# A change to a kernel

A Trainium2 kernel in Tile for eight cores. Each change is traced through the code before it is run; then its result is given, and at the end why.

## The inputs

From the reference program:

~~~python
kernel_name = 'mk_vit_tower_cls_d1_tok_img1024_r4_2f946e'
~~~

The reference program's inputs, by name, type and shape, before any split over the cores:

~~~text
x: bfloat16 [64, 3, 96, 96]
cls_tok: bfloat16 [1, 1, 256]
L0_tok_W: bfloat16 [768, 256]
L0_tok_b: bfloat16 [256]
L0_attn_norm1_w: bfloat16 [256]
L0_attn_norm1_b: bfloat16 [256]
L0_attn_wq: bfloat16 [256, 256]
L0_attn_bq: bfloat16 [256]
L0_attn_wk: bfloat16 [256, 256]
L0_attn_bk: bfloat16 [256]
L0_attn_wv: bfloat16 [256, 256]
L0_attn_bv: bfloat16 [256]
L0_attn_wg: bfloat16 [256, 256]
L0_attn_bg: bfloat16 [256]
L0_attn_wo: bfloat16 [256, 256]
L0_attn_bo: bfloat16 [256]
L0_attn_gn_w: bfloat16 [256]
L0_attn_gn_b: bfloat16 [256]
L0_attn_norm2_w: bfloat16 [256]
L0_attn_norm2_b: bfloat16 [256]
L0_attn_w_in: bfloat16 [256, 1364]
L0_attn_b_in: bfloat16 [1364]
L0_attn_w_out: bfloat16 [682, 256]
L0_attn_b_out: bfloat16 [256]
L0_ffn_gate_w: bfloat16 [64, 256]
L0_ffn_gate_bias: bfloat16 [64]
L0_ffn_eg_w: bfloat16 [64, 128, 256]
L0_ffn_eu_w: bfloat16 [64, 128, 256]
L0_ffn_ed_w: bfloat16 [64, 256, 128]
L0_ffn_sg_w: bfloat16 [256, 256]
L0_ffn_su_w: bfloat16 [256, 256]
L0_ffn_sd_w: bfloat16 [256, 256]
~~~

## The kernel

This version passes the check below. Parts that the changes do not touch are left out, as marked.

~~~python
import numpy as np
from concourse import bass, mybir
BF, F16, F32 = mybir.dt.bfloat16, mybir.dt.float16, mybir.dt.float32
ACT = mybir.ActivationFunctionType
ALU = mybir.AluOpType
AX = mybir.AxisListType
EPS = 1e-5
TILES = [(0, 111), (112, 111), (224, 74)]
FCH = [(j * 128, min(128, 682 - j * 128)) for j in range(6)]
T = 298
def input_shard_spec():
    ax = ("core_a", "core_b", "hbm")
    return {"x": (ax, None, None, None), "L0_ffn_eg_w": (ax, None, None), "L0_ffn_eu_w": (ax, None, None),
            "L0_ffn_ed_w": (ax, None, None)}
def _consts():
    import ml_dtypes
    ident = np.eye(128, dtype=np.float32)
    gamma = 1.0 - 2.0 ** (-5.0 - np.arange(16))
    tok = np.arange(111)
    img, pos = tok // 37, tok % 37
    diff = pos[None, :] - pos[:, None]
    ok = (img[None, :] == img[:, None]) & (diff >= 0)
    D = np.zeros((128, 4, 2, 2, 111), np.float32)
# ... lines 24 to 54 left out
def kernel(tc, ins, outs):
    nc = tc.nc
    out = outs[0]
    C = {k: nc.inline_tensor(v, name="cst_" + k) for k, v in _consts().items()}
    w = {k.replace("L0_attn_", "").replace("L0_ffn_", "").replace("L0_", ""): v for k, v in ins.items()}
    from contextlib import ExitStack
    ENG = mybir.EngineType
    I32 = mybir.dt.int32
    with ExitStack() as es:
        cp = es.enter_context(tc.tile_pool(name="const", bufs=1))
        sp = es.enter_context(tc.tile_pool(name="work", bufs=1))
        dp = es.enter_context(tc.tile_pool(name="dram", bufs=1, space=bass.MemoryType.DRAM))
        def load(eng, shape, src, name, dt=BF):
            t = cp.tile(shape, dt, name=name)
            eng.dma_start(out=t[:], in_=src)
            return t
        epst = cp.tile([128, 2], F32, name="epst")
        nc.vector.memset(epst[:, 0:1], EPS)
        nc.vector.memset(epst[:, 1:2], EPS * EPS)
        zero = cp.tile([128, 256], BF, name="zero")
        nc.vector.memset(zero[:], 0.0)
        xs = cp.tile([96, 3, 8, 96], BF, name="xs", tag="xs")
        xv = w["x"].rearrange("b c (g py) w -> c b g (py w)", py=8)
        blob = cp.tile([128, 698], BF, name="blob")
        tokw = cp.tile([128, 6, 256], BF, name="tokw")
        tv = w["tok_W"].rearrange("(k p) e -> p k e", p=128)
        for c in range(3):
            nc.sync.dma_start(out=xs[:, c].rearrange("p py w -> p (py w)"), in_=xv[c])
            if c == 0:
                nc.sync.dma_start(out=blob[:, 0:698], in_=C["blob"][:, :])
        nc.sync.dma_start(out=tokw[:], in_=tv)
        identb, identh = blob[:, 0:128], blob[:, 128:256].bitcast(F16)
        lists, ind = blob[0:64, 256:386], blob[0:2, 386:498]
        slotrow, iot, par = blob[0:1, 498:562], blob[0:64, 562:692].bitcast(F32), blob[:, 692:696].bitcast(F32)
        clsb = cp.tile([2, 256], BF, name="clsb")
        nc.sync.dma_start(out=clsb[0:1, :], in_=w["cls_tok"].rearrange("a b e -> (a b) e"))
        nc.sync.dma_start(out=clsb[1:2, :], in_=w["tok_b"][None, :])
        vecs = [cp.tile([32, 128], BF, name=f"vecs{a}") for a in range(2)]
        for t in vecs:
            nc.gpsimd.memset(t[:], 0.0)
        VI = {}
# ... lines 96 to 110 left out
        rows = cp.tile([1, 3, 256], BF, name="rows")
        W = {}
        wen = cp.tile([128, 8, 3, 256], BF, name="wen", tag="big")
        def load_experts(a, b):
            nc.sync.dma_start(out=wen[:, a:b, 0, :], in_=w["eg_w"][a:b].rearrange("l i h -> i l h"))
            nc.sync.dma_start(out=wen[:, a:b, 1, :], in_=w["eu_w"][a:b].rearrange("l i h -> i l h"))
            nc.sync.dma_start(out=wen[:, a:b, 2, :], in_=w["ed_w"][a:b].rearrange("l (p k) i -> p l (k i)", k=2))
        W["wv"] = load(nc.sync, [128, 2, 256], w["wv"].rearrange("(k p) e -> p k e", p=128), "wv")
        load_experts(0, 2)
        for k in ["wq", "wk", "wg"]:
            W[k] = load(nc.sync, [128, 2, 256], w[k].rearrange("(k p) e -> p k e", p=128), k)
        nc.sync.dma_start(out=rows[:, 0, :], in_=w["bv"][None, :])
        load_experts(2, 4)
        Dm = load(nc.sync, [128, 4, 444], C["D"][:, :].rearrange("p (r f) -> p r f", r=4), "Dm", F16)
        load_experts(4, 8)
        W["wo"] = load(nc.sync, [128, 2, 256], w["wo"].rearrange("(k p) e -> p k e", p=128), "wo")
        nc.sync.dma_start(out=rows[:, 1, :], in_=w["bo"][None, :])
        w_in = load(nc.sync, [128, 2, 1364], w["w_in"].rearrange("(k p) e -> p k e", p=128), "w_in")
        w_out = cp.tile([128, 6, 256], BF, name="w_out")
        nc.sync.dma_start(out=w_out[:, 0:5, :], in_=w["w_out"][0:640, :].rearrange("(k p) e -> p k e", p=128))
        nc.sync.dma_start(out=w_out[0:42, 5, :], in_=w["w_out"][640:682, :])
        nc.sync.dma_start(out=rows[:, 2, :], in_=w["b_out"][None, :])
        gw = load(nc.sync, [64, 256], w["gate_w"][:, :], "gw")
        gbias = cp.tile([128, 64], BF, name="gbias")
        nc.sync.dma_start(out=gbias[:], in_=w["gate_bias"][None, :].broadcast_to([128, 64]))
        wsn = cp.tile([128, 2, 3, 256], BF, name="wsn")
        nc.sync.dma_start(out=wsn[:, :, 0, :], in_=w["sg_w"].rearrange("(c p) h -> p c h", p=128))
        nc.sync.dma_start(out=wsn[:, :, 1, :], in_=w["su_w"].rearrange("(c p) h -> p c h", p=128))
        for c in range(2):
            nc.sync.dma_start(out=wsn[:, c, 2, :].rearrange("p (k i) -> p k i", k=2),
                              in_=w["sd_w"][:, c * 128:c * 128 + 128].rearrange("(p k) i -> p k i", k=2))
        tri = load(nc.sync, [128, 160], C["tri"][:, :], "tri", F16)
        pinned = cp.tile([1, 1], F32, name="pinned")
        onesr = cp.tile([1, 128], BF, name="onesr")
        nc.gpsimd.memset(onesr[:], 1.0)
        def pin(func, dep):
            nc.scalar.activation(pinned[:], dep, func, bias=epst[0:1, 0:1], scale=0.0)
        pin(ACT.Sqrt, epst[0:1, 0:1])
        V = lambda k, j=0: vec[VI[k] // 32][:, VI[k] % 32 + j:VI[k] % 32 + j + 1]
        with tc.tile_pool(name="psA", bufs=2, space=bass.MemoryType.PSUM) as ps, \
                tc.tile_pool(name="psS", bufs=1, space=bass.MemoryType.PSUM) as psS, \
                tc.tile_pool(name="wk", bufs=2) as wk:
            def padded(name, width=T):
                t = sp.tile([128, 2, width], F16, name=name)
                nc.gpsimd.memset(t[:, :, 111:112], 0.0)
                nc.gpsimd.memset(t[:, :, 223:224], 0.0)
                return t
            pT = sp.tile([128, 6, 8, 37], BF, name="pT")
            nc.vector.memset(pT[:, :, :, 0:1], 0.0)
            xnT, x2T, xT = padded("xnT"), padded("x2T"), padded("xT")
            sTp = [cp.tile([128, 4, 462], F16, name="sT0"), sp.tile([128, 4, 462], F16, name="sT1")]
            for t in sTp:
                nc.gpsimd.memset(t[:, :, 444:462], 0.0)
            comb = sp.tile([128, 3, 64], F16, name="comb")
            nc.gpsimd.memset(comb[:], 0.0)
            onec = cp.tile([128, 1], F16, name="onec")
            nc.gpsimd.memset(onec[:], 1.0)
            c64 = cp.tile([128, 64], F16, name="c64")
            nc.gpsimd.memset(c64[:], 64.0)
            ones64 = cp.tile([64, 64], BF, name="ones64")
            nc.gpsimd.memset(ones64[:], 1.0)
            combT = sp.tile([64, 336], F16, name="combT")
            nc.gpsimd.memset(combT[:, T:], 0.0)
            lst = sp.tile([1, 72], I32, name="lst")
            nc.gpsimd.memset(lst[:], 0)
            wsT = sp.tile([128, 2, 6, 128], BF, name="wsT")
            weT = sp.tile([128, 8, 6, 128], BF, name="weT")
            wall = dp.tile([4, 8, 2, 128, 768], BF, name="wall")
            mvs = [sp.tile([128, 3, 2], F32, name=f"mv{i}") for i in range(2)]
# ... lines 180 to 182 left out
            def rsqrt(dst, src, tmp):
                nc.vector.tensor_scalar(dst.bitcast(I32), src.bitcast(I32), -0.5, float(0x5F3759DF), op0=ALU.mult, op1=ALU.add)
                for _ in range(2):
                    nc.vector.scalar_tensor_tensor(tmp, dst, -0.5, dst, op0=ALU.mult, op1=ALU.mult)
                    nc.vector.tensor_tensor(tmp, tmp, src, op=ALU.mult)
                    nc.vector.scalar_tensor_tensor(dst, tmp, 1.5, dst, op0=ALU.add, op1=ALU.mult)
            def prep_out(wp, dst, e1):
                e1(dst[:, 0:4], wp[:, 0:4])
                e1(dst[:, 4:6].rearrange("p a f -> p (a f)").rearrange("p (h k) -> p k h", k=2), wp[:, 4:6])
            def prep_in(src, tag):
                wp = (psS if tag[0] == "S" else ps).tile([128, 6, 128], BF, tag=tag, name="wp")
                sv = src.rearrange("p a f -> p (a f)")
                for b in range(6):
                    nc.tensor.transpose(wp[:, b, :], sv[:, b * 128:b * 128 + 128], identb[:])
                return wp
            def prep(src, dst, tag, e1):
                prep_out(prep_in(src, tag), dst, e1)
# ... lines 200 to 203 left out
            def send(pc):
                cc.remote_dma_broadcast_einops(wall[pc], weT[:, 2 * pc:2 * pc + 2].rearrange("p l a f -> p l (a f)"),
                                               remote_sem=recv, repeat="R p l f -> S R l p f")
            def tr2(z, n):
                tp = [ps.tile([128, 112], F16, tag="AB"[ch], name="p" + "AB"[ch]) for ch in range(2)]
                for ch in range(2):
                    nc.tensor.transpose(tp[ch][:, :n], z[:n, ch * 128:(ch + 1) * 128], identh[0:n, 0:n])
                return tp
            def warm(k):
                for _ in range(k):
                    nc.tensor.matmul(dummy[:], zero[:, 0:128], zero[:], start=True, stop=True)
            def warm2(k):
                for j in range(k):
                    d = ps.tile([128, 256], F32, tag="AB"[j % 2], name="p" + "AB"[j % 2])
                    nc.tensor.matmul(d[:], zero[:, 0:128], zero[:], start=True, stop=True)
            def affine(tp, n, t0, dst, kw, kb):
                nc.scalar.activation(dst[:, 0, t0:t0 + n], tp[0][:, :n], ACT.Identity, bias=V(kb, 0), scale=V(kw, 0))
                nc.vector.tensor_scalar(dst[:, 1, t0:t0 + n], tp[1][:, :n], V(kw, 1), V(kb, 1), op0=ALU.mult, op1=ALU.add)
            def vec_prep(a):
                vps = ps.tile([128, 32], BF, tag="A", name="pA")
                nc.tensor.transpose(vps[:], vecs[a][:], identb[0:32, 0:32])
                vec[a] = cp.tile([128, 32], F32, name=f"vec{a}")
                vc(vec[a][:], vps[:])
            man = es2.enter_context(tc.manual_schedule(engines={ENG.PE, ENG.DVE, ENG.Activation, ENG.Pool}))
            dummy = psS.tile([128, 256], F32, tag="S3", name="dummy")
            warm(11)
            xr = sp.tile([96, 3, 6, 8, 16], BF, name="xr")
            hp = [psS.tile([128, 256], F32, tag=f"S{i}", name=f"hp{i}") for i in range(3)]
            pv = pT[:].rearrange("p k b t -> p k (b t)")
            h = [sp.tile([128, 256], F32, name=f"h{i}") for i in range(3)]
            x0 = [sp.tile([128, 256], F32, name=f"x0{i}") for i in range(3)]
            def patch_in(c):
                vc(xr[:, c], xs[:, c].rearrange("p py (gw px) -> p gw py px", px=16))
                pp = ps.tile([128, 6, 96], BF, tag="A", name="pA")
                for g in range(6):
                    nc.tensor.transpose(pp[:, g, :], xr[:, c, g].rearrange("p py px -> p (py px)"), identb[0:96, 0:96])
                return pp
            def patch_out(c, pp):
                for half in range(2):
                    dst = pT[:, c * 2 + half, :, 1:37].rearrange("p b (gh gw) -> p gw b gh", gw=6)
                    src = pp[:].rearrange("p gw (b gh ph) -> p ph gw b gh", b=8, gh=6)[:, half]
                    (vc if c == 1 else ac)(dst, src)
            def embed(i, kc):
                t0, n = TILES[i]
                nc.tensor.matmul(hp[i][:n], pv[:, kc, i * 111:i * 111 + n], tokw[:, kc, :], start=kc == 0, stop=False)
# ... lines 249 to 259 left out
            wvc = cp.tile([128, 2, 256], F16, name="wvc")
            mwv = cp.tile([128, 32], F32, name="mwv")
            bvc = cp.tile([1, 256], F16, name="bvc")
            mbv = cp.tile([1, 16], F32, name="mbv")
            wv3 = W["wv"][:].rearrange("p k (h d) -> p (k h) d", d=16)
            bv3 = rows[:, 0, :].rearrange("p (h d) -> p h d", d=16)
            nc.vector.tensor_reduce(mwv[:], wv3, AX.X, ALU.add)
            nc.vector.scalar_tensor_tensor(wvc[:].rearrange("p k (h d) -> p (k h) d", d=16), mwv[:].unsqueeze(2).broadcast_to([128, 32, 16]),
                                           -1.0 / 16, wv3, op0=ALU.mult, op1=ALU.add)
            rsx = [sp.tile([128, 1], F32, name=f"rsx{i}") for i in range(3)]
            mv1, zs, rz = [], [], []
            for i, (t0, n) in enumerate(TILES):
# ... lines 272 to 274 left out
                st = wk.tile([128, 6], F32, tag="st")
                mv = sp.tile([128, 2], F32, name=f"mvx{i}")
                r2 = sp.tile([128, 1], F32, name=f"rsz{i}")
# ... lines 278 to 283 left out
            def ln1z(i):
                n = TILES[i][1]
                nc.vector.reciprocal(rz[i][:n], rz[i][:n])
                z = wk.tile([128, 256], F16, tag="z", name="z")
                nc.vector.tensor_scalar(z[:n], hp[i][:n], mv1[i][:n, 0:1], rz[i][:n], op0=ALU.subtract, op1=ALU.mult)
                return tr2(z, n)
            dummy = psS.tile([128, 256], F32, tag="S3", name="dummy1")
            vec_prep(0)
            bkm = cp.tile([128, 2], F32, name="bkm")
            bkm0 = cp.tile([128, 2], F32, name="bkm0")
# ... lines 294 to 313 left out
            def x0f(i):
                n = TILES[i][1]
                nc.gpsimd.tensor_scalar(x0[i][:n], h[i][:n], mv1[i][:n, 0:1], rsx[i][:n], op0=ALU.subtract, op1=ALU.mult)
            x0f(0)
            qT = sp.tile([128, 2, T], F16, name="qT")
            kT = [sp.tile([128, 2, T], F16, name=f"kT{j}") for j in range(2)]
            gate = sp.tile([128, 2, T], F16, name="gate")
            gatew = sp.tile([128, 2, T], F16, name="gatew")
            gateb = sp.tile([128, 2, T], F16, name="gateb")
            def pr(wm, ch, tag):
                p = ps.tile([128, T], F32, tag=tag, name="p" + tag)
                for k in range(2):
                    nc.tensor.matmul(p[:], W[wm][:, k, ch * 128:ch * 128 + 128], xnT[:, k, :], start=k == 0, stop=k == 1)
                return p
            def vproj(i, tag, e):
                t0, n = TILES[i]
                vp = ps.tile([128, 256], F32, tag=tag, name="p" + tag)
                for k in range(2):
                    nc.tensor.matmul(vp[:n], xnT[:, k, t0:t0 + n], wvc[:, k, :], start=k == 0, stop=False)
                nc.tensor.matmul(vp[:n], onesr[:, :n], bvc[:], start=False, stop=True)
                v = sp.tile([128, 256], F16, name=f"v{i}")
                e(v[:n], vp[:n])
                return v
# ... lines 337 to 346 left out
            nc.vector.tensor_reduce(mbv[:], bv3, AX.X, ALU.add)
            nc.vector.scalar_tensor_tensor(bvc[:].rearrange("p (h d) -> p h d", d=16), mbv[:].unsqueeze(2).broadcast_to([1, 16, 16]),
                                           -1.0 / 16, bv3, op0=ALU.mult, op1=ALU.add)
            prep_out(wp1, weT[:, 1], ac)
# ... lines 351 to 369 left out
            gb32 = cp.tile([128, 64], F32, name="gb32")
# ... lines 371 to 375 left out
            def scores(i, rows):
                t0, n = TILES[i]
                for r in rows:
                    t = psS.tile([128, 4, 111], F32, tag=f"S{r}", name="sps")
                    for ch in range(2):
                        for j in range(2):
                            nc.tensor.matmul(t[:n, ch * 2 + j, :n], kT[j][r * 32:r * 32 + 32, ch, t0:t0 + n],
                                             qT[r * 32:r * 32 + 32, ch, t0:t0 + n], start=True, stop=True)
                    sps[i, r] = t
            q3 = lambda a, n: a.rearrange("p (a q) -> p a q", a=4)[:, :, :n]
            def raw(i, r):
                n = TILES[i][1]
                t = wk.tile([128, 444], F16, tag="raw", name="raw")
                ac(q3(t[:n], n), sps[i, r][:n, :, :n])
                raws[i, r] = t
            def mask(i, r):
                n = TILES[i][1]
                src = q3(raws[i, r][:n], n) if r % 2 else sps[i, r][:n, :, :n]
                nc.vector.tensor_tensor(q3(sTp[i % 2][:n, r, 0:444], n), src, q3(Dm[:n, r, :], n), op=ALU.mult)
            def av(i):
                n = TILES[i][1]
                rp = rps[i] = ps.tile([128, 256], F32, tag="B", name="pB")
                for hd in range(16):
                    ch, r, j = hd // 8, (hd % 8) // 2, hd % 2
                    c0 = (ch * 2 + j) * 111
                    nc.tensor.matmul(rp[:, hd * 16:hd * 16 + 16], sTp[i % 2][:n, r, c0:c0 + 128], vs[i][:n, hd * 16:hd * 16 + 16],
                                     start=True, stop=True)
                sq = sqs[i] = wk.tile([128, 256], F32, tag="sq", name="sq")
                nc.scalar.activation(sq[:n], rp[:n], ACT.Square, scale=0.25)
            def proj0(i):
                t0, n = TILES[i]
                ap_ = aps[i] = ps.tile([128, 256], F32, tag="A", name="pA")
                for ch in range(2):
                    nc.tensor.matmul(ap_[:n], gateb[:, ch, t0:t0 + n], W["wo"][:, ch, :], start=ch == 0, stop=False)
                nc.tensor.matmul(ap_[:n], onesr[:, :n], rows[:, 1, :], start=False, stop=False)
            def red(i):
                n = TILES[i][1]
                var = vars_[i] = wk.tile([128, 16], F32, tag="var", name="var")
                nc.vector.tensor_reduce(var[:n], sqs[i][:n].rearrange("p (h d) -> p h d", d=16), AX.X, ALU.add)
                nc.scalar.activation(var[:n], var[:n], ACT.Sqrt, bias=epst[:n, 0:1])
            def gnm(i):
                n = TILES[i][1]
                var = vars_[i]
                nc.vector.reciprocal(var[:n], var[:n])
                gn = gns[i] = wk.tile([128, 256], F16, tag="z", name="gn")
                nc.vector.tensor_tensor(gn[:n].rearrange("p (h d) -> p h d", d=16), rps[i][:n].rearrange("p (h d) -> p h d", d=16),
                                        var[:n].unsqueeze(2).broadcast_to([n, 16, 16]), op=ALU.mult)
                tps[i] = tr2(gn, n)
            def mTf(i):
                t0, n = TILES[i]
                mT = wk.tile([128, 2, 111], F16, tag="mT")
                for ch in range(2):
                    nc.vector.tensor_tensor(mT[:, ch, :n], tps[i][ch][:, :n], gatew[:, ch, t0:t0 + n], op=ALU.mult)
                ap_ = aps[i]
                for ch in range(2):
                    nc.tensor.matmul(ap_[:n], mT[:, ch, :n], W["wo"][:, ch, :], start=False, stop=ch == 1)
            def ln2a(i):
                n = TILES[i][1]
                x1 = x1s[i] = wk.tile([128, 256], F32, tag="x1", name="x1")
                nc.vector.tensor_tensor(x1[:n], aps[i][:n], x0[i][:n], op=ALU.add)
                rr[i] = sp.tile([128, 256], F32, name=f"r1{i}")
                nc.gpsimd.tensor_tensor(rr[i][:n], x1[:n], h[i][:n], op=ALU.add)
                hi[i] = sp.tile([128, 256], F16, name=f"hi{i}")
                lo[i] = sp.tile([128, 256], F16, name=f"lo{i}")
                nc.gpsimd.tensor_copy(hi[i][:n], rr[i][:n])
                nc.gpsimd.tensor_tensor(lo[i][:n], rr[i][:n], hi[i][:n], op=ALU.subtract)
                st = wk.tile([128, 6], F32, tag="st")
                mv = wk.tile([128, 2], F32, tag="mv")
                rs = wk.tile([128, 1], F32, tag="rs")
# ... lines 445 to 450 left out
            def ln2z(i, mv, rs):
                t0, n = TILES[i]
                rq = wk.tile([128, 1], F32, tag="rq", name="rq")
                nc.vector.reciprocal(rq[:n], rs[:n])
                z = wk.tile([128, 256], F16, tag="z2", name="z2")
                if i == 2:
                    nc.vector.tensor_scalar(z[:n], x1s[i][:n], mv[:n, 0:1], rq[:n], op0=ALU.subtract, op1=ALU.mult)
                else:
                    nm = wk.tile([128, 1], F32, tag="nm")
                    nc.vector.scalar_tensor_tensor(nm[:n], mv[:n, 0:1], -1.0, rq[:n], op0=ALU.mult, op1=ALU.mult)
                    nc.scalar.activation(z[:n], x1s[i][:n], ACT.Identity, bias=nm[:n], scale=rq[:n])
                return z
            def ln2t(i, z):
                tps[i] = tr2(z, TILES[i][1])
            def ln2c(i):
                t0, n = TILES[i]
                affine(tps[i], n, t0, x2T, "norm2_w", "norm2_b")
# ... lines 468 to 523 left out
            yp = [psS.tile([128, 256], F32, tag=f"S{i}", name=f"y{i}") for i in range(3)]
            def res(i):
                t0, n = TILES[i]
                nc.tensor.matmul(yp[i][:n], onesr[:, :n], rows[:, 2, :], start=True, stop=False, skip_group_check=True)
                for part in (hi, lo):
                    nc.tensor.matmul(yp[i][:n], identh[0:n, 0:n], part[i][:n], start=False, stop=False, skip_group_check=True)
# ... lines 530 to 540 left out
            gT = cp.tile([128, 2, 64], BF, name="gT")
            def ffn_down(j, f):
                fn = FCH[j][1]
                for i, (t0, n) in enumerate(TILES):
                    nc.tensor.matmul(yp[i][:n], f[:fn, t0:t0 + n], w_out[:fn, j, :], start=False, stop=j == 5, skip_group_check=True)
            fl = None
            for j, (f0, fn) in enumerate(FCH):
                up = ps.tile([128, T], F32, tag="A", name="pA")
                gp = ps.tile([128, T], F32, tag="B", name="pB")
# ... lines 550 to 553 left out
                s = wk.tile([128, T], F16, tag="s")
                nc.scalar.activation(s[:fn], up[:fn], ACT.Silu, bias=V("bu", j)[:fn])
                f = wk.tile([128, T], F16, tag="f")
# ... lines 557 to 559 left out
                if j == 1:
                    gps = psS.tile([128, 2, 64], BF, tag="S3", name="gps")
# ... lines 562 to 568 left out
            lp = psS.tile([128, 3, 64], F32, tag="S3", name="lp")
            nc.vector.memset(lp[:], 0.0)
            mv3 = [sp.tile([128, 2], F32, name=f"mvy{i}") for i in range(3)]
            rs3 = [sp.tile([128, 1], F32, name=f"rsy{i}") for i in range(3)]
            def ln3s(i):
                n = TILES[i][1]
                st = wk.tile([128, 6], F32, tag="st", name="st")
                nc.vector.bn_stats(st[:n], yp[i][:n])
                nc.vector.bn_aggr(mv3[i][:n], st[:n])
                nc.scalar.activation(rs3[i][:n], mv3[i][:n, 1:2], ACT.Sqrt, bias=epst[:n, 0:1])
            zt = [None] * 3
            def ln3z(i):
                n = TILES[i][1]
                rq = wk.tile([128, 1], F32, tag="rq", name="rq")
                nc.vector.reciprocal(rq[:n], rs3[i][:n])
                z = zt[i] = sp.tile([128, 256], F16, name=f"zt{i}")
                if i > 0:
                    nc.vector.tensor_scalar(z[:n], yp[i][:n], mv3[i][:n, 0:1], rq[:n], op0=ALU.subtract, op1=ALU.mult)
                else:
                    nm = wk.tile([128, 1], F32, tag="nm", name="nm")
                    nc.vector.scalar_tensor_tensor(nm[:n], mv3[i][:n, 0:1], -1.0, rq[:n], op0=ALU.mult, op1=ALU.mult)
                    nc.scalar.activation(z[:n], yp[i][:n], ACT.Identity, bias=nm[:n], scale=rq[:n])
                return z
            def ln3t(i, tp):
                t0, n = TILES[i]
                for ch in range(2):
                    vc(xT[:, ch, t0:t0 + n], tp[ch][:, :n])
                for ch in range(2):
                    nc.tensor.matmul(lp[:n, i, :], xT[:, ch, t0:t0 + n], gT[:, ch, :], start=ch == 0, stop=ch == 1)
            sc = sp.tile([128, 3, 64], F32, name="sc")
            gs = sp.tile([128, 3, 8], F32, name="gs")
            m8 = sp.tile([128, 3, 8], F32, name="m8")
            t8 = sp.tile([128, 3, 8], F32, name="t8")
            cw = sp.tile([128, 3, 64], F16, name="cw")
            e8 = lambda a: a.rearrange("p (g e) -> p g e", e=8)
            def route(i):
                nc.vector.scalar_tensor_tensor(sc[:, i], sc[:, i], 0.5, gb32[:], op0=ALU.mult, op1=ALU.add)
                nc.vector.tensor_reduce(gs[:, i], e8(sc[:, i]), AX.X, ALU.max)
            def route2(i):
                nc.vector.scalar_tensor_tensor(e8(sc[:, i]), gs[:, i].unsqueeze(2).broadcast_to([128, 8, 8]), m8[:, i, 3:4], e8(sc[:, i]),
                                               op0=ALU.is_ge, op1=ALU.mult)
            def tanh(i):
                nc.scalar.activation(sc[:, i], lp[:, i], ACT.Tanh, scale=0.5)
            def gu(wg):
                gp = ps.tile([128, T], F32, tag="A", name="pA")
                up = ps.tile([128, T], F32, tag="B", name="pB")
                for k in range(2):
                    nc.tensor.matmul(gp[:], wg(k), xT[:, k, 0:T], start=k == 0, stop=k == 1)
                for k in range(2):
                    nc.tensor.matmul(up[:], wg(2 + k), xT[:, k, 0:T], start=k == 0, stop=k == 1)
                s = wk.tile([128, T], F16, tag="s", name="s")
                nc.scalar.activation(s[:], gp[:], ACT.Silu)
                return s, up
            def down(m, wd, last=False):
                for i, (t0, n) in enumerate(TILES):
                    nc.tensor.matmul(yp[i][:n], m[:, t0:t0 + n], wd, start=False, stop=last, skip_group_check=True)
            def mx(i):
                nc.vector.max(m8[:, i], gs[:, i])
            def top(i):
                nc.vector.max(t8[:, i], sc[:, i])
            def sel(i):
                nc.vector.tensor_scalar(cw[:, i], sc[:, i], t8[:, i, 5:6], None, op0=ALU.is_ge)
            ln3s(0)
            ln3s(1)
            z0 = ln3z(0)
            ln3s(2)
            pin(ACT.Silu, rs3[2][0:1, 0:1])
            tp0 = tr2(z0, TILES[0][1])
            tp1 = tr2(ln3z(1), TILES[1][1])
            ln3t(0, tp0)
            tanh(0)
            z2 = ln3z(2)
            tp2 = tr2(z2, TILES[2][1])
            ln3t(1, tp1)
            tanh(1)
            route(0)
            ln3t(2, tp2)
            tanh(2)
            ms = []
            for c in range(2):
                s, up = gu(lambda b, c=c: wsT[:, c, b, :])
                upc = wk.tile([128, T], F32, tag="upc", name="upc")
                ac(upc[:], up[:])
                m = wk.tile([128, T], F16, tag="ms", name="ms")
                nc.gpsimd.tensor_tensor(m[:], upc[:], s[:], op=ALU.mult)
                ms.append(m)
            def shared(c):
                down(ms[c], wsT[:, c, 4:6, :].rearrange("p a f -> p (a f)"))
            route(1)
            mx(0)
            mx(1)
            route2(0)
            route(2)
            route2(1)
            mx(2)
            top(0)
            top(1)
            route2(2)
            sel(0)
            sel(1)
            top(2)
            sm = sp.tile([128, 3], F32, name="sm")
            nc.vector.tensor_reduce(sm[:, 0:2], t8[:, 0:2, 0:6], AX.X, ALU.add)
            sel(2)
            nc.vector.tensor_reduce(sm[:, 2:3], t8[:, 2, 0:6], AX.X, ALU.add)
            dummy = psS.tile([128, 256], F32, tag="S3", name="dummy4")
            warm(2)
            vk = psS.tile([64, 68], F32, tag="S3", name="vk")
            nc.tensor.matmul(vk[:, 0:64], onesr[:, 0:64], slotrow, start=True, stop=False)
            for i, (t0, n) in enumerate(TILES):
                nc.tensor.matmul(vk[:, 0:64], c64[:n], cw[:n, i, :], start=False, stop=i == 2)
            nc.tensor.matmul(vk[:, 64:65], slotrow, onesr[:, 0:1], start=True, stop=False)
            for i, (t0, n) in enumerate(TILES):
                nc.tensor.matmul(vk[:, 64:65], cw[:n, i, :], c64[:n, 0:1], start=False, stop=i == 2)
            nc.vector.tensor_scalar(sm[:], sm[:], 1e-8, None, op0=ALU.add)
            top8 = sp.tile([1, 8], F32, name="top8")
            topi = sp.tile([1, 8], I32, name="topi")
            lstA = sp.tile([1, 8], I32, name="lstA")
            lstR = sp.tile([1, 8], I32, name="lstR")
            vcol = sp.tile([64, 1], F32, name="vcol")
            urf = sp.tile([64, 2], F32, name="urf")
            ur = sp.tile([64, 2], BF, name="ur")
            rank = sp.tile([64, 1], F32, name="rank")
            gtm = sp.tile([64, 64], F32, name="gtm")
            nc.vector.max(top8[:], vk[0:1, 0:64])
            vc(vcol[:], vk[:, 64:65])
            vc(topi[:], top8[:])
            nc.vector.tensor_scalar(urf[:, 0:1], vcol[:], 64.0, None, op0=ALU.is_ge)
            nc.vector.tensor_scalar(lstA[:], topi[:], 63, None, op0=ALU.bitwise_and)
            nc.vector.scalar_tensor_tensor(urf[:, 1:2], vcol[:], 64.0 * 33, urf[:, 0:1], op0=ALU.is_lt, op1=ALU.mult)
            nc.vector.scalar_tensor_tensor(gtm[:], vk[:, 0:64], vcol[:], ones64[:], op0=ALU.is_gt, op1=ALU.mult, accum_out=rank[:])
            vc(ur[:], urf[:])
            shared(0)
            warm2(5)
            cq = psS.tile([64, 4], F32, tag="S3", name="cq")
            nc.tensor.matmul(cq[:, 0:2], lists[:, 64:128], ur[:], start=True, stop=True)
            oneh = sp.tile([64, 72], F16, name="oneh")
            nc.vector.reciprocal(sm[:], sm[:])
            def combf(i):
                nc.vector.scalar_tensor_tensor(comb[:, i], cw[:, i], sm[:, i:i + 1], sc[:, i], op0=ALU.mult, op1=ALU.mult)
            for i in range(3):
                combf(i)
            shared(1)
            ctp = ps.tile([64, T], F16, tag="A", name="pA")
            for i, (t0, n) in enumerate(TILES):
                m = min(112, T - t0)
                nc.tensor.transpose(ctp[:, t0:t0 + m], comb[:m, i, :], identh[0:m, 0:m])
            ac(combT[:, 0:T], ctp[:])
            warm2(7)
            t4 = sp.tile([64, 4], F32, name="t4")
            nc.vector.tensor_scalar(t4[:, 0:1], cq[:, 0:1], -1.0, None, op0=ALU.add)
            nc.vector.tensor_scalar(t4[:, 1:2], cq[:, 1:2], -1.0, -8.0, op0=ALU.mult, op1=ALU.max)
            oneh8 = sp.tile([64, 8], F16, name="oneh8")
            nc.vector.tensor_scalar(oneh8[:], iot[:, 0:8], rank[:], t4[:, 0:1], op0=ALU.add, op1=ALU.is_equal)
            nc.vector.scalar_tensor_tensor(t4[:, 2:3], t4[:, 0:1], 1.0, t4[:, 1:2], op0=ALU.add, op1=ALU.add)
            nc.vector.tensor_scalar(oneh[:, 64:72], oneh8[:], urf[:, 1:2], None, op0=ALU.mult)
            nc.vector.tensor_scalar(t4[:, 3:4], rank[:], t4[:, 2:3], None, op0=ALU.is_lt)
            vc(lst[:, 0:1], t4[0:1, 2:3])
            nc.vector.tensor_scalar(oneh[:, 0:64], iot[:, 0:64], rank[:], t4[:, 3:4], op0=ALU.is_equal, op1=ALU.mult)
            lp_ = psS.tile([1, 72], F32, tag="S3", name="lp_")
            nc.tensor.matmul(lp_[:], lists[:, 128:129], oneh[:], start=True, stop=True)
            vc(lstR[:], lp_[:, 64:72])
            vc(lst[:, 4:68], lp_[:, 0:64])
            NS, NB = 12, 6
            cbs = [sp.tile([128, T], F16, name=f"cb{j}") for j in range(NS + NB)]
            cbk = lambda k: cbs[NS + k] if k < NB else cbs[k % NS]
            combS = sp.tile([64, T], F16, name="combS")
            combD = dp.tile([64, T], F16, name="combD")
            def cb_pe(k, e):
                cbp = ps.tile([128, T], F32, tag="AB"[k % 2], name="p" + "AB"[k % 2])
                nc.tensor.matmul(cbp[:], oneh[:, k:k + 1].broadcast_to([64, 128]), combT[:, 0:T], start=True, stop=True)
                e(cbk(k)[:], cbp[:])
            c8 = sp.tile([111, 3, 8], F16, name="c8")
            sel8 = sp.tile([111, 3, 8], F16, name="sel8")
            rl8 = sp.tile([111, 3, 8], F16, name="rl8")
            P = [sp.tile([111, 8, 32], F16, name=f"P{i}") for i in range(3)]
            Pw = [sp.tile([111, 8, 32], F16, name=f"Pw{i}") for i in range(3)]
            wide = lambda a: a.unsqueeze(2).broadcast_to([111, 8, 32])
            cols = lambda a, g: a[:, 4 * g:4 * g + 4, :].rearrange("p e c -> p (e c)")
            xgs = [sp.tile([128, 2, 128], F16, name=f"xgs{g}") for g in range(2)]
            wts = [sp.tile([128, 3, 111], F16, name=f"wts{g}") for g in range(2)]
            mgs = [sp.tile([128, 128], F16, name=f"mgs{g}") for g in range(2)]
            ogs = [sp.tile([128, 256], F16, name=f"ogs{g}") for g in range(2)]
            rw = [sp.tile([128, 768], BF, name=f"rw{j}") for j in range(8)]
            def chosen():
                clp = psS.tile([111, 3, 8], F32, tag="S3", name="clp")
                for i, (t0, n) in enumerate(TILES):
                    nc.tensor.matmul(clp[:, i, :], combT[:, t0:t0 + 111], oneh[:, 64:72], start=True, stop=True)
                nc.vector.tensor_scalar(sel8[:], clp[:], 0.0, None, op0=ALU.not_equal)
                vc(c8[:], clp[:])
            def spread():
                csp = psS.tile([64, T], F32, tag="S3", name="csp")
                nc.tensor.matmul(csp[:], oneh[:, 0:64], combT[:, 0:T], start=True, stop=True)
                ac(combS[:], csp[:])
                nc.gpsimd.dma_start(out=combD[:], in_=combS[:])
            def places():
                rk8 = psS.tile([111, 3, 8], F32, tag="S3", name="rk8")
                for i in range(3):
                    for j in range(i):
                        nc.tensor.matmul(rk8[:, i, :], onec[0:111].broadcast_to([111, 111]), sel8[:, j, :], start=j == 0, stop=False)
                    nc.tensor.matmul(rk8[:, i, :], tri[0:111, 0:111], sel8[:, i, :], start=i == 0, stop=True)
                nc.vector.scalar_tensor_tensor(rl8[:], rk8[:], 1.0, sel8[:], op0=ALU.add, op1=ALU.mult)
            def picks(a, b):
                for i in range(a, b):
                    nc.vector.tensor_tensor(P[i][:], wide(rl8[:, i, :]), tri[0:111, 128:160].unsqueeze(1).broadcast_to([111, 8, 32]),
                                            op=ALU.is_equal)
            def gather(g):
                xg = ps.tile([128, 2, 128], F32, tag="AB"[g], name="p" + "AB"[g])
                for hf in range(2):
                    for i, (t0, n) in enumerate(TILES):
                        nc.tensor.matmul(xg[:, hf, :], zt[i][:n, hf * 128:hf * 128 + 128], cols(P[i][:n], g), start=i == 0, stop=i == 2)
                ac(xgs[g][:], xg[:])
            def weigh():
                for i in range(3):
                    nc.gpsimd.tensor_tensor(Pw[i][:], P[i][:], wide(c8[:, i, :]), op=ALU.mult)
            def turn(g):
                wp = psS.tile([128, 3, 112], F16, tag="S3", name="wtp")
                for i in range(3):
                    nc.tensor.transpose(wp[:, i, 0:111], cols(Pw[i], g), identh[0:111, 0:111])
                ac(wts[g][:], wp[:, :, 0:111])
            def pgu(g):
                gp = ps.tile([128, 128], F32, tag="A", name="pA")
                up = ps.tile([128, 128], F32, tag="B", name="pB")
                for o, b0 in ((gp, 0), (up, 2)):
                    for j in range(4):
                        for k in range(2):
                            nc.tensor.matmul(o[:, 32 * j:32 * j + 32], rw[4 * g + j][:, (b0 + k) * 128:(b0 + k) * 128 + 128],
                                             xgs[g][:, k, 32 * j:32 * j + 32], start=k == 0, stop=k == 1)
                s = wk.tile([128, 128], F16, tag="sg", name="sg")
                nc.scalar.activation(s[:], gp[:], ACT.Silu)
                nc.vector.tensor_tensor(mgs[g][:], up[:], s[:], op=ALU.mult)
            def pdown(g):
                op = ps.tile([128, 256], F32, tag="AB"[g], name="p" + "AB"[g])
                for j in range(4):
                    nc.tensor.matmul(op[32 * j:32 * j + 32, :], mgs[g][:, 32 * j:32 * j + 32], rw[4 * g + j][:, 512:768], start=True, stop=True)
                ac(ogs[g][:], op[:])
            def scatter(g):
                for i, (t0, n) in enumerate(TILES):
                    nc.tensor.matmul(yp[i][:n], wts[g][:, i, :n], ogs[g][:], start=False, stop=False, skip_group_check=True)
            stages = {0: [chosen], 0.5: [places],
                      1: [lambda: picks(0, 1)], 1.5: [spread, lambda: cb_pe(2, ac)],
                      2: [lambda: picks(1, 3)], 2.5: [lambda: cb_pe(3, ac)],
                      3.5: [lambda: gather(0), lambda: gather(1), weigh, lambda: cb_pe(4, ac)],
                      4.5: [lambda: cb_pe(5, ac), lambda: turn(0)],
                      5: [lambda: pgu(0)], 5.5: [lambda: turn(1)],
                      6: [lambda: pdown(0)],
                      7: [lambda: scatter(0), lambda: pgu(1)],
                      8: [lambda: pdown(1)],
                      9: [lambda: scatter(1)]}
            cb_pe(0, ac)
            cb_pe(1, ac)
            def run(a, b):
                for k in sorted(stages):
                    if a <= k < b:
                        for f in stages[k]:
                            f()
            cc.wait_inc(recv, 64, acquire=[wall[:]])
            mm = [sp.tile([128, T], F16, name=f"mm{j}") for j in range(4)]
            wsl = [sp.tile([128, 768], BF, name=f"wsl{j}") for j in range(NS)]
            wflat = wall[:].rearrange("c r l p f -> (c r l) p f")
            why = "the list holds numbers of experts, 0 to 63, and their count is 1 to 64"
            SP = [ENG.SP]
            total = nc.values_load(lst[0:1, 0:1], min_val=0, max_val=64, skip_runtime_bounds_check_because=why)
            def load_ids(src):
                return nc.values_load_multi_w_load_instructions(src, engines=SP, min_val=0, max_val=63, skip_runtime_bounds_check_because=why)[1]
            def fetch(dst, e):
                nc.sync.dma_start(out=dst[:], in_=wflat[bass.ds(e, 1)].rearrange("e p f -> (e p) f"))
            def first():
                ids = load_ids(lstA[0:1, 0:4])
                for k in range(4):
                    fetch(wsl[k], ids[k])
                ids = load_ids(lstR[0:1, 0:4])
                for k in range(4):
                    fetch(rw[k], ids[k])
                ids = load_ids(lstA[0:1, 4:8])
                for k in range(4, 6):
                    fetch(wsl[k], ids[k % 4])
                i2 = load_ids(lstR[0:1, 4:8])
                for k in range(4):
                    fetch(rw[4 + k], i2[k])
                return ids
            def chunk(k0, n, ids):
                ks = range(k0, k0 + n)
                if k0 == 0:
                    ids = first()
                for k in ks:
                    if k >= 6:
                        if k % 4 == 0 or ids is None:
                            ids = load_ids(lst[0:1, 4 + k - k % 4:8 + k - k % 4])
                        fetch(wsl[k % NS], ids[k % 4])
                for k in ks:
                    if k >= NB:
                        nc.sync.dma_start(out=cbk(k)[:], in_=combD[k:k + 1, :].broadcast_to([128, T]))
                for k in ks:
                    run(k, k + 0.5)
                    s, up = gu(lambda b: wsl[k % NS][:, b * 128:b * 128 + 128])
                    run(k + 0.5, k + 1)
                    uc = wk.tile([128, T], F16, tag="uc", name="uc")
                    nc.vector.tensor_tensor(uc[:], s[:], cbk(k)[:], op=ALU.mult)
                    if k >= LAG:
                        down(mm[(k - LAG) % 4], wsl[(k - LAG) % NS][:, 512:768])
                    nc.vector.tensor_tensor(mm[k % 4][:], up[:], uc[:], op=ALU.mult)
                return ids
            LAG = 3
            def end(k1):
                run(k1, 10)
                for k in range(max(k1 - LAG, 0), k1):
                    down(mm[k % 4], wsl[k % NS][:, 512:768], last=k == k1 - 1)
                for i, (t0, n) in enumerate(TILES):
                    (ac if i == 1 else vc)(fin[i][:n], yp[i][:n])
            def nest(k0, n, ids):
                ids = chunk(k0, n, ids)
                k1 = k0 + n
                with tc.If(total <= k1 + 1) as cmp:
                    with tc.If(total <= k1) as even:
                        end(k1)
                    with even.Else():
                        chunk(k1, 1, ids)
                        end(k1 + 1)
                with cmp.Else():
                    if k1 == 62:
                        chunk(k1, 2, ids)
                        end(64)
                    else:
                        nest(k1, 2, ids)
            fin = [sp.tile([128, 256], BF, name=f"fin{i}") for i in range(3)]
            nest(0, 2, None)
            es2.close()
        every = [cp.tile([128, 8, 256], BF, name=f"every{i}") for i in range(3)]
        ov = out.rearrange("(r i) n d -> (i n) r d", r=8)
        PIECES = [(0, 0, 74), (0, 74, 37), (1, 0, 37), (1, 37, 74), (2, 0, 74)]
        with tc.collective(replica_groups=[list(range(8))], shared_outs=[e[:] for e in every], sems=len(PIECES)) as c2:
            for q, (i, a, m) in enumerate(PIECES):
                c2.remote_dma_broadcast_einops(every[i][a:a + m], fin[i][a:a + m], remote_sem=c2.sems[q], repeat="R p f -> S p R f")
            for q, (i, a, m) in enumerate(PIECES):
                c2.wait_inc(c2.sems[q], 16, acquire=[every[i][a:a + m]])
        for q, (i, a, m) in enumerate(PIECES):
            (nc.sync, nc.scalar)[q % 2].dma_start(out=ov[i * 111 + a:i * 111 + a + m], in_=every[i][a:a + m])
~~~

## The check

Each version is built for the chip and then run in the instruction-level simulator with its race detector on. The run must end, and the outputs must be finite and agree with the reference within bounds. A version can fail by a data race, a semaphore race, a deadlock, NaN or inf, wrong values, a read of memory that it has not written, or a refusal by the build. The simulator fills memory that was never written with NaN and refuses most reads of bytes that still belong to an earlier tile. Tile gives a tile its slot at its first write; tiles of one tag take their slots in the order in which the code first writes them, while other ready work may be reordered; a deadlock over slots is found when the kernel is built. The race detector takes semaphore waits and drains, with what follows from them, as order. Queue order serves between TensorE's matmuls and transposes, except in the row-tile case below; on another engine it does not order a compute instruction's write after an earlier compute instruction's read, whatever the distance. It also counts as data races, when nothing orders them, two engines on one PSUM bank and 32-partition quadrant, reads included; two matmuls from different row tiles of one tiling mode into one bank and quadrant; and two Pool instructions in which different Q7 cores both read or both write the same 16 partitions, the cores being counted from each operand's start partition. A wait on an engine's compute instruction covers its earlier compute instructions. Most reads of SBUF or PSUM bytes last written under another tensor's name are refused, padding included.

## Change 1, to the kernel above

~~~diff
--- before.py
+++ after.py
@@ -823,6 +823,7 @@
                         for f in stages[k]:
                             f()
             cc.wait_inc(recv, 64, acquire=[wall[:]])
+            FIRST = 10
             mm = [sp.tile([128, T], F16, name=f"mm{j}") for j in range(4)]
             wsl = [sp.tile([128, 768], BF, name=f"wsl{j}") for j in range(NS)]
             wflat = wall[:].rearrange("c r l p f -> (c r l) p f")
@@ -847,6 +848,8 @@
                 for k in range(4):
                     fetch(rw[4 + k], i2[k])
                 return ids
+            def weights(k):
+                nc.sync.dma_start(out=cbk(k)[:], in_=combD[k:k + 1, :].broadcast_to([128, T]))
             def chunk(k0, n, ids):
                 ks = range(k0, k0 + n)
                 if k0 == 0:
@@ -856,23 +859,24 @@
                         if k % 4 == 0 or ids is None:
                             ids = load_ids(lst[0:1, 4 + k - k % 4:8 + k - k % 4])
                         fetch(wsl[k % NS], ids[k % 4])
-                for k in ks:
-                    if k >= NB:
-                        nc.sync.dma_start(out=cbk(k)[:], in_=combD[k:k + 1, :].broadcast_to([128, T]))
+                if k0 > 0:
+                    for k in ks:
+                        weights(k)
                 for k in ks:
                     run(k, k + 0.5)
                     s, up = gu(lambda b: wsl[k % NS][:, b * 128:b * 128 + 128])
                     run(k + 0.5, k + 1)
+                    if NB <= k + 4 < FIRST:
+                        weights(k + 4)
                     uc = wk.tile([128, T], F16, tag="uc", name="uc")
                     nc.vector.tensor_tensor(uc[:], s[:], cbk(k)[:], op=ALU.mult)
-                    if k >= LAG:
-                        down(mm[(k - LAG) % 4], wsl[(k - LAG) % NS][:, 512:768])
+                    if k >= 2 and k != FIRST - 1:
+                        j = k - 2 if k < FIRST else k - 3
+                        down(mm[j % 4], wsl[j % NS][:, 512:768])
                     nc.vector.tensor_tensor(mm[k % 4][:], up[:], uc[:], op=ALU.mult)
                 return ids
-            LAG = 3
             def end(k1):
-                run(k1, 10)
-                for k in range(max(k1 - LAG, 0), k1):
+                for k in range(k1 - 3, k1):
                     down(mm[k % 4], wsl[k % NS][:, 512:768], last=k == k1 - 1)
                 for i, (t0, n) in enumerate(TILES):
                     (ac if i == 1 else vc)(fin[i][:n], yp[i][:n])
@@ -892,7 +896,7 @@
                     else:
                         nest(k1, 2, ids)
             fin = [sp.tile([128, 256], BF, name=f"fin{i}") for i in range(3)]
-            nest(0, 2, None)
+            nest(0, FIRST, None)
             es2.close()
         every = [cp.tile([128, 8, 256], BF, name=f"every{i}") for i in range(3)]
         ov = out.rearrange("(r i) n d -> (i n) r d", r=8)
~~~

### Trace

1. The diff, hunk by hunk.
 - `FIRST = 10` is added after `cc.wait_inc(recv, 64, ...)`; it is a Python constant.
 - `weights(k)` is a new helper: one DMA on `nc.sync` from `combD[k:k+1]`, broadcast to 128 partitions, into `cbk(k)`.
 - In `chunk`, the leading `cbk` loads run only when `k0 > 0`. For the first chunk, `weights(k + 4)` is issued inside the loop. The lag of `down` becomes 2 below 10 and 3 from 10 on, with nothing at k=9. These touch `cbs`, `mm`, `wsl` and the `yp` banks (tags S0 to S2).
 - `LAG` goes. `end` loses `run(k1, 10)` and its `max(..., 0)`.
 - `nest(0, 2, None)` becomes `nest(0, FIRST, None)`, so ten trips run before the first `tc.If`.

2. Expert ids in the first chunk. `first()` fetches `wsl[0..5]` from `lstA` and returns the ids of `lstA[4:8]`. At k=6, `k % 4 == 0 or ids is None` is false, so `ids[2]` is `lstA[6]`, position 6; k=7 takes `ids[3]`, position 7. At k=8 the slice is `lst[0:1, 12:16]`, and since the list starts at column 4 these are positions 8 to 11. k=8 and k=9 take entries 0 and 1. The destinations `wsl[6..9]` are distinct among `NS` = 12 and not yet used. The returned ids cover positions 8 to 11, so k=10 with `ids[2]` and k=11 with `ids[3]` are right, and k=12 reloads `lst[16:20]`.

3. Can the fixed ten trips do harm when `total` is under 10? `oneh[:, 0:64]` is `(iot == rank)` multiplied by `rank < t4[2]`, and `t4[2]` is the value put in `lst[0]`. A column k at or past `total` is therefore zero. Then `lp_` gives id 0 there, `cb_pe` gives a zero row, and `combS`, hence `combD[k]`, is zero too. Positions 6 and 7 instead take an id from `lstA`, masked with 63 and so a legal expert. The fetch reads `wall`, which is acquired already. `uc = s * 0` is zero and `mm` is zero, because the weights are finite. The surplus trips add zero to `yp`, as the surplus trips of a two-wide chunk do with a small `total`.

4. Who writes `combD` before its first read? `spread` sits at stage 1.5, so it runs in `run(1.5, 2)` at k=1: the matmul, `ac(combS...)`, then `nc.gpsimd.dma_start(out=combD[:], in_=combS[:])`. The new reads: k=2 gives `weights(6)`, k=3 gives 7, k=4 gives 8, k=5 gives 9; k=6 would give 10, which fails `< FIRST`; k=0 and 1 give 4 and 5, below `NB`. The first read is thus traced after the write, and the DMA-to-DMA dependency gets a completion wait. Had the loads stayed at the head of the chunk they would have preceded the write; the `if k0 > 0` guard removes that case.

5. Are the `cbk` targets right? k=6..9 are `cbs[6..9]`; k<6 are `cbs[12..17]`, filled by `cb_pe`: 0 and 1 before the chunk, 2 at 1.5, 3 at 2.5, 4 at 3.5, 5 at 4.5. Each comes before `uc` of its trip, since `run(k + 0.5, k + 1)` precedes it. For later chunks, k=10 uses `cbs[10]` and k=12 uses `cbs[0]`. k=18 reuses `cbs[6]`, whose reader, `uc` at k=6, lies far earlier and is tracked under the same tile. No slot is read unwritten.

6. Could the SP queue block itself? Its order as traced is: fetches 0..5 and `rw` with their id loads, fetches 6..9 with one more id load before 8, then weights 6 to 9. The loads wait for `lstA`, `lstR` and `lst`, all written by DVE before the chunk. For their data the fetches wait on `wall` and registers only. `weights(6)` waits for the Pool-issued DMA, which needs `combT`, `oneh` and PE/ACT work. That PE work precedes `gu(2)` and needs nothing from SP beyond `wsl[0]` and `wsl[1]`, fetched earlier. No cycle appears. Both endpoints are SBUF or DRAM, and the row read uses the same legal broadcast source as the removed line.

7. The `down` schedule. k=2 takes j=0, k=3 takes 1, k=5 takes 3, k=8 takes 6; k=9 takes none.
 - With `end(10)`: 7, 8, 9.
 - With `chunk(10, 1)`: k=10 takes 7, then `end(11)` takes 8, 9, 10.
 - With `chunk(10, 2)`: 7 and 8, then `end(12)` takes 9, 10, 11.
 - At the far end, `chunk(62, 2)` takes 59 and 60, then `end(64)` takes 61, 62, 63.
 Every expert is added exactly once. The smallest `k1` reaching `end` is 10, so `range(k1 - 3, k1)` needs no clamp.

8. Is `mm` overwritten too soon? Four buffers: k=4 writes `mm[0]`, read by `down` of 0 at k=2. k=9 writes `mm[1]`, holding 5, read at k=7. k=10 writes `mm[2]`, holding 6, read at k=8. k=11 writes `mm[3]`, holding 7, read at k=10. k=12 writes `mm[0]`, holding 8, read at k=11. Each read is traced before the overwrite, so the write-after-read wait exists. `wsl[0]` is refetched for k=12, after its `down` at k=2.

9. Does the shorter lag make a cycle under `manual_schedule`? PE at trip k does its stage, `gu(k)`, the half stage, then `down(k-2)`. That needs `mm` from DVE at k-2, which needs `up(k-2)` and `cbk(k-2)`, all earlier in PE and ACT order. DVE work in between (`picks(1, 3)` at k=2, the `mgs` product at k=5) needs only earlier results. It closes.

10. PSUM slots, tags A and B, two each. At k=3: `gu` takes A and B, `gather(0)` A, `gather(1)` B, `cb_pe(4)` A. The B for `gather(1)` frees when `mm[2]` has read `up(2)`, earlier on DVE; the third A needs Silu to have read `gp(3)`, issued on ACT before. At 4.5, `cb_pe(5)` takes the B of `gather(1)`, already copied by `ac`. At k=5, `pgu(0)` needs a B, freed by `mm[0]` of trip 4 or by the `ac` of `cb_pe(5)`. At k=8, `pdown(1)` takes a B whose older holders have been read. The stages keep the relative order they had against `gu`, so nothing waits on a later instruction.

11. Was `run(k1, 10)` still needed? The ten trips cover `run(0, 0.5)` to `run(9.5, 10)`. `scatter(0)` runs at 7 and `scatter(1)` at 9, before any `end`. No stage is lost, and none runs twice, because later calls start at 10. The `yp` accumulation has `start=False` throughout, and the `last` flag falls on the final `down` in each branch. The Trainium skill states that TensorE matmuls start and complete in program order, so the moved `down` calls on `yp` still accumulate in order.

12. Nesting. k1 takes 10, 12, ..., 62, so the `k1 == 62` branch is reached and recursion stops. `total <= 11` splits into `end(10)` and `chunk(10, 1)` with `end(11)`. No tile is added, so space is unchanged. The left-out lines hold nothing these steps depend on anew.

13. Weighing. No fault came out of the indices, the stage coverage, the buffer lifetimes or the slot order. The riskiest new access is `weights(6)` reading `combD` within the block that writes it; `NB <= k + 4 < FIRST` places it at k=2, after `spread` at 1.5, which closes it. A small residue remains for SP register use, with one more group of four ids loaded in the first block. The version is expected to pass.

Verdict before the run: it passes the check (chance of passing: 88 in 100).

### Result

The version passed the check.

## Why change 1 passed

A near version produced NaN or inf:

~~~text
concourse.bass_interp.WorkerFailure: Worker process crashed during simulation: 1 (exit code 1), 2 (exit code 1), 3 (exit code 1), 4 (exit code 1), 5 (exit code 1), 6 (exit code 1), 7 (exit code 1), 8 (exit code 1)
Worker 1 raised bass_rust.NonfiniteError: combD_1141 has 38144 nan elements, 100%
(The other workers' errors are in this exception's `raised`, and on stderr.)
~~~

From that version to this one:

~~~diff
--- before.py
+++ after.py
@@ -849,4 +849,6 @@
                     fetch(rw[4 + k], i2[k])
                 return ids
+            def weights(k):
+                nc.sync.dma_start(out=cbk(k)[:], in_=combD[k:k + 1, :].broadcast_to([128, T]))
             def chunk(k0, n, ids):
                 ks = range(k0, k0 + n)
@@ -858,11 +860,13 @@
                             ids = load_ids(lst[0:1, 4 + k - k % 4:8 + k - k % 4])
                         fetch(wsl[k % NS], ids[k % 4])
-                for k in ks:
-                    if k >= NB:
-                        nc.sync.dma_start(out=cbk(k)[:], in_=combD[k:k + 1, :].broadcast_to([128, T]))
+                if k0 > 0:
+                    for k in ks:
+                        weights(k)
                 for k in ks:
                     run(k, k + 0.5)
                     s, up = gu(lambda b: wsl[k % NS][:, b * 128:b * 128 + 128])
                     run(k + 0.5, k + 1)
+                    if NB <= k + 4 < FIRST:
+                        weights(k + 4)
                     uc = wk.tile([128, T], F16, tag="uc", name="uc")
                     nc.vector.tensor_tensor(uc[:], s[:], cbk(k)[:], op=ALU.mult)
~~~

The change makes the first chunk ten trips wide, so the chunk that writes `combD` now also needs rows 6 to 9 of it. The write is in `spread`, a stage at 1.5, which runs from `run(k + 0.5, k + 1)` at k=1. A load at the head of that chunk is issued before the write exists, so Tile has no write for it to wait on.

The near version kept that head loop, `for k in ks: if k >= NB:`. With k from 0 to 9 it reads rows 6 to 9 of a buffer nobody has written, and the simulator's fill is NaN. Its message names `combD_1141`, 100% NaN, so no part of what it read had been written. The printed 38144 is 128 × 298, one row of `combD` broadcast to 128 partitions. The message names no instruction, but the head loop's loads are the only use of `combD` that the differing lines move, and the version without them in the first chunk passed.

Here `if k0 > 0:` removes the head loads from the first chunk, and `if NB <= k + 4 < FIRST: weights(k + 4)` issues rows 6, 7, 8 and 9 at k=2, 3, 4 and 5, after `spread`. Tile then orders each load behind the write. In the version before the change the first chunk was two wide, so no k in it reached `NB`.

On a chip. No chip run of this version is shown, and a pass in the simulator leaves that open.

The trace in hindsight. The forecast was right. Step 4 decided it: it placed the write at k=1 and the first read at k=2, and foresaw that head loads "would have preceded the write", which the near version's run bears out.

Two details are false. Step 9: "all earlier in PE and ACT order"; from k-2 = 6 on, as for `down` at k=8, `cbk(k-2)` is filled by the DMA of `weights` on the SP queue, so the order there rests on step 6. Step 11: "`start=False` throughout"; `res` opens `yp` with `start=True`.

Step 3's count rests on `lists`, built in the left-out `_consts`. The pass settles step 13's doubt about SP registers for this build.

To carry over. When a first chunk is widened so that it contains both the stage that writes a buffer and reads of that buffer, check that every read of that buffer in the chunk is issued after that stage, not at the chunk's head.
